# A change to a kernel

A Trainium2 kernel in raw Bass. Each change is traced through the code before it is run; then its result is given, and at the end why.

## The inputs

From the reference program:

~~~python
kernel_name = 'mk_seq_postln_d4_jaxref_r8_6eb67b'
~~~

The reference program's inputs, by name, type and shape:

~~~text
L0_attn_x: float32 [16, 256, 128]
L0_attn_Wq: float32 [128, 128]
L0_attn_bq: float32 [128]
L0_attn_Wk: float32 [128, 128]
L0_attn_bk: float32 [128]
L0_attn_Wv: float32 [128, 128]
L0_attn_bv: float32 [128]
L0_attn_Wo: float32 [128, 128]
L0_attn_bo: float32 [128]
L0_ffn_router_w: float32 [128, 8]
L0_ffn_w1: float32 [8, 128, 512]
L0_ffn_b1: float32 [8, 512]
L0_ffn_w2: float32 [8, 512, 128]
L0_ffn_b2: float32 [8, 128]
L1_attn_W: float32 [384, 128]
L1_attn_b: float32 [384]
L1_ffn_W_r: float32 [128, 128]
L1_ffn_W_k: float32 [128, 128]
L1_ffn_W_v: float32 [128, 128]
L1_ffn_mu_r: float32 [128]
L1_ffn_mu_k: float32 [128]
L2_attn_Wq: float32 [128, 128]
L2_attn_Wk: float32 [128, 128]
L2_attn_Wv: float32 [128, 128]
L2_attn_Wo: float32 [128, 128]
L2_ffn_W_r: float32 [128, 128]
L2_ffn_W_k: float32 [128, 128]
L2_ffn_W_v: float32 [128, 128]
L2_ffn_mu_r: float32 [128]
L2_ffn_mu_k: float32 [128]
L3_attn_W_q: float32 [128, 64]
L3_attn_W_k: float32 [128, 64]
L3_attn_W_v: float32 [128, 64]
L3_attn_W_o: float32 [64, 128]
L3_ffn_gate_w: float32 [16, 128]
L3_ffn_w1: float32 [16, 128, 512]
L3_ffn_w2: float32 [16, 512, 128]
~~~

## The kernel

This version passes the check below. Parts that the changes do not touch are left out, as marked.

~~~python
from contextlib import ExitStack
import numpy as np
import concourse.bass as bass
from concourse import mybir
P = 128
D = 128
SEQS = 16
S = 256
TILES = SEQS * S // P
HEADS = 16
DH = D // HEADS
SLOTS = 4
EPS = 1e-5
E0 = 8
# ... lines 15 to 19 left out
E3 = 16
# ... lines 21 to 30 left out
AX = mybir.AxisListType
# ... lines 32 to 35 left out
class Seq:
    def __init__(self, n, slot, least, turn):
        self.n, self.slot, self.least, self.turn = n, slot, least, turn
    def back(self, k):
        return self.n - (k if isinstance(self.n, int) else min(k, self.least))
# ... lines 41 to 58 left out
        self.res, self.res_sb = slots("res", [P, 2, D]), sem("res_sb" + name)
# ... lines 60 to 66 left out
def wait(eng, sem, n):
    if isinstance(n, int) and n <= 0:
        return
    eng.wait_ge(sem, n)
# ... lines 71 to 73 left out
def post_norm_stack(nc, x, mats, cols, rows, router0, pack0,
                    w_l3, wo_l3, gate, pack3, out):
    with ExitStack() as ctx:
        def sb(name, shape, dt=F32, at=ctx):
            return at.enter_context(nc.sbuf_tensor(name, shape, dt))
        def sem(name):
            return ctx.enter_context(nc.semaphore(name))
        xg = sb("xg", [P, TILES, D])
# ... lines 82 to 88 left out
        ident = sb("ident", [P, P])
        ident16 = sb("ident16", [P, P], BF16)
        ones = sb("ones", [P, P])
        upto = sb("upto", [P, 2, P])
# ... lines 93 to 103 left out
        res, res_sb, ln_x = every.res, every.res_sb, every.ln_x
# ... lines 105 to 107 left out
        EM = max(E0, E3)
        NG = GROUPS0 + 1
        LD = 64
# ... lines 111 to 117 stand in the diff
        base3 = sb("base3", [P, 2, E3])
        dump = sb("dump", [P, TILES])
        upto16 = sb("upto16", [P, P], BF16)
        ones16 = sb("ones16", [P, P], BF16)
# ... lines 122 to 127 left out
        lg = [sb(f"lg{i}", [P, 2, EM]) for i in range(2)]
        top = [sb(f"top{i}", [P, 2, 8]) for i in range(2)]
        topi = [sb(f"topi{i}", [P, 2, 8], U32) for i in range(2)]
# ... lines 131 to 137 stand in the diff
        gap = [sb(f"gap{i}", [P, 2, EM]) for i in range(2)]
        eg = [sb(f"eg{i}", [P, 2, EM]) for i in range(2)]
        place = [sb(f"place{i}", [P, 2, 2], U32) for i in range(SLOTS)]
# ... lines 141 to 147 stand in the diff
            mr = [sb(f"mr{i}", [P, 2, 2, HP], F32, mem) for i in range(2)]
            mp = [sb(f"mp{i}", [P, 2, 2, 3, HP], BF16, mem) for i in range(2)]
            mt = [sb(f"mt{i}", [6 * HP, S], BF16, mem) for i in range(2)]
# ... lines 151 to 160 left out
        p1 = psum("p1", [P, 512])
# ... lines 162 to 166 left out
        consts_v = sem("consts_v")
        w_in = sem("w_in")
# ... lines 169 to 196 left out
        o_rc2 = sem("o_rc2")
        o_nrm = sem("o_nrm")
        ont_ps = sem("ont_ps")
# ... lines 200 to 206 stand in the diff
        rows_moved = [sem(f"rows_moved{i}") for i in range(SLOTS)]
        xrt_ps, xrt_sb = sem("xrt_ps"), sem("xrt_sb")
        SPLITS = 16 * (2 * len(PAIRS) + 1)
# ... lines 210 to 215 left out
        def load_x(sp, q, done, normed):
# ... lines 217 to 225 left out
            wait_apart(sp, xt_ps, done + q.back(3), passed)
            sp.dma_start(xs[q.slot][:, :, :], xg[:, bass.ds(2 * q.n, 2), :]).then_inc(x_loaded[q.slot], 16)
        def transpose_x(pe, q, done):
            pe.wait_ge(x_loaded[q.slot], 16 * (done // SLOTS + q.turn + 1))
            pe.transpose(p0[:, 0:P], xs[q.slot][:, 0, :], ident[:, :])
            pe.transpose(p0[:, P:S], xs[q.slot][:, 1, :], ident[:, :]).then_inc(xt_ps, 1)
# ... lines 232 to 300 left out
        def heads_tensor(pe, a, g, causal, layer, routed):
            def half(stack, q, g, at_head):
                return stack[q.slot][HALF * g:HALF * g + HALF, at_head, :]
            def scores(qt, jt, qm, jm, u):
# ... lines 305 to 331 left out
                for e in range(2):
                    if qm:
                        keys = half(ks, qm, gm, 2 * bm + e)
                        queries = half(qs, qm, gm, 2 * bm + e)[:, qtile * P:qtile * P + P]
                        k0, k1 = (qtile * P, qtile * P + P) if causal else (0, S)
                        last_m = pe.matmul(mine[:, e * S + k0:e * S + k1], queries, keys[:, k0:k1],
                                           start=not causal, stop=e == 1 or not causal)
                    if qt:
                        keys = half(ks, qt, gt, 2 * bt + e)[:, ktile * P:ktile * P + P]
                        queries = half(qs, qt, gt, 2 * bt + e)
                        k0, k1 = (ktile * P, ktile * P + P) if causal else (0, S)
# ... lines 343 to 375 left out
            def between(at, j, u):
# ... lines 377 to 380 left out
                if j == 1 and (q := at(0)):
                    xq = xt[q.slot][:, 1:1 + S]
# ... lines 383 to 644 left out
        pt0, pt1, pm0, pm1, po0, po1 = (b[:, i, :] for b in (pt, pm, po) for i in range(2))
# ... lines 646 to 660 left out
        def single_tensor(pe, g, n):
            def step(at):
# ... lines 663 to 685 left out
                if (q := at(0)):
                    pe.wait_ge(xt_sb, g + q.n + 1)
                    wait(pe, kq_sb, 2 * q.n)
                    xq = xt[q.slot][:, 1:1 + S]
# ... lines 690 to 724 left out
        def single_vector(dve, n):
            def step(at):
                at = behind(at, 1)
                if (q := at(2)):
                    s = q.slot % 2
                    dve.wait_ge(e1_sb, 2 * (q.n + 1))
                    wait(dve, vn_sb, 2 * q.back(1))
                    nc.vector.reciprocal(inv1[s][:, :], sum1[s][:, :]).then_inc(inv1_sb, 1)
                if (q := at(1)):
                    s = q.slot % 2
                    dve.wait_ge(s1_ps, q.n + 1)
                    nc.vector.tensor_reduce(m1[s][:, :], (pt1, pm1)[s][:, :].rearrange("p (t k) -> p t k", t=2), AX.X,
                                            ALU.max).then_inc(s1_nb, 1)
                    dve.wait_ge(s1_nb, 2 * q.n + 1)
                    nc.vector.tensor_scalar(nb1[s][:, :], m1[s][:, :], -1.0 / D, None,
                                            ALU.mult).then_inc(s1_nb, 1)
                if (q := at(0)):
                    s = q.slot % 2
                    dve.wait_ge(v1_ps, q.n + 1)
                    wait(dve, vn_sb, 2 * (q.back(1)))
                    nc.vector.tensor_tensor(v1[s][:, :, :], pt0[:, 0:S].rearrange("p (t d) -> p t d", t=2),
                                            row("bv1").unsqueeze(1).to_broadcast([P, 2, D]), ALU.add).then_inc(v1_sb, 1)
                if (q := at(4)):
                    norm_apply(dve, q, n, bank=(po0, po1)[q.slot % 2])
                if (q := at(3)):
# ... lines 750 to 759 stand in the diff
            act.wait_ge(w_in, W_IN)
            act.wait_ge(consts_v, CONSTS_V)
            kinds = (("r1", "mr1"), ("m1", "mk1"), ("r2", "mr2"), ("m2", "mk2"))
# ... lines 763 to 767 left out
        def mixing_tensor(pe, a, g, n, layer):
            now = [mat(f"{w}{layer}") for w in "rm"]
            before = [w_before[:, 2 * layer - 2 + c, :] for c in range(2)]
# ... lines 771 to 797 left out
        def mixing_scalar(act, a, g, layer):
            def step(at):
                if (q := at(0)):
                    copy_xt(act, q, g)
                if (q := at(1)):
                    s = q.slot % 2
                    act.wait_ge(k_ps, a + q.n + 1)
                    wait(act, ka_sb, a + q.back(1))
                    nc.scalar.activation(kr[s][:, :], pt0[:, 0:S], ACT.Relu).then_inc(kr_sb, 1)
                    act.wait_ge(r_ps, a + q.n + 1)
                    wait(act, gv_sb, a + q.back(3))
# ... lines 809 to 811 left out
                    wait(act, vf_ps, a + q.back(1))
                    nc.scalar.activation(ka[s][:, :], kr[s][:, :], ACT.Square).then_inc(ka_sb, 1)
            sweep(act, 4, step)
        def mixing_vector(dve, a, n):
            def step(at):
                if (q := at(3)):
                    norm_apply(dve, q, n)
                if (q := at(2)):
                    s = q.slot % 2
                    dve.wait_ge(vf_ps, a + q.n + 1)
                    nc.vector.tensor_tensor(gv[s][:, :, :], pt1[:, 0:S].rearrange("p (t d) -> p t d", t=2),
                                            rs[q.slot][:, :, :], ALU.mult).then_inc(gv_sb, 1)
                    dve.wait_ge(gv_sb, a + q.n + 1)
                    nc.vector.tensor_tensor(res[q.slot][:, :, :], gv[s][:, :, :], xg[:, bass.ds(2 * q.n, 2), :],
                                            ALU.add).then_inc(res_sb, 1)
                    norm_stats(dve, q, n)
            sweep(dve, 4, step)
        def mixing_pool(pool, n):
            def step(at):
                if (q := at(2)):
# ... lines 832 to 855 stand in the diff
                    load_x(sp, q, g, n)
                if (q := at(6)):
                    wait_apart(sp, ln_x, 2 * (n + q.n + 1), passed)
                    sp.dma_start(xg[:, bass.ds(2 * q.n, 2), :], rows3[q.slot][:, :, 0:D]).then_inc(rows_moved[q.slot], 16)
            sweep(sp, 7, step)
        def linear_tensor(pe, g, n, a):
            logits, ranks = pm0[:, S:S + 2 * E3], pm1[:, S:S + 2 * E3]
            def step(far):
                at = behind(far, 1)
                if (q := far(0)):
                    wait(pe, xt_sb, g + q.n)
                    transpose_x(pe, q, g)
# ... lines 868 to 909 stand in the diff
                if (q := at(0)):
                    xq = xt[q.slot][:, 1:1 + S]
                    pe.wait_ge(xt_sb, g + q.n + 1)
                    wait(pe, qt3_sb, q.n)
                    wait(pe, vt3_sb, q.n)
                    pe.matmul(p1[:, 0:S], wl[:, 0:2, :].rearrange("p a b -> p (a b)"), xq,
# ... lines 916 to 932 stand in the diff
                    pe.wait_ge(xrt_sb, a + q.n + 1)
                    if at(1):
                        pe.wait_ge(zq_sb, at(1).n + 1)
                    wait(pe, lg_sb, a + q.n)
                    for t in range(2):
                        last = pe.matmul(logits[:, t * E3:t * E3 + E3], xrt[q.slot % 2][:, t * P:t * P + P], rw3[:, :],
# ... lines 939 to 941 left out
        def linear_scalar(act, g, a):
            def step(far):
                at = behind(far, 1)
                if (q := far(7)):
                    exp_gaps(act, q, a, E3)
                if (q := far(0)):
                    copy_xt(act, q, g)
# ... lines 949 to 955 stand in the diff
                    nc.scalar.copy(xrt[q.slot % 2][:, :], po0[:, S:2 * S]).then_inc(xrt_sb, 1)
                if (q := at(0)):
# ... lines 958 to 976 stand in the diff
                    if chosen is not None and (q := far(6)):
# ... lines 978 to 1038 stand in the diff
        def linear_pool(pool, n, a):
            def step(at):
                if (q := at(8)):
# ... lines 1042 to 1052 left out
        xs0 = nc.dram_tensor("sorted0", (E0 * ROOM0 + 8 * S, RW), F32).ap()
        yd0 = nc.dram_tensor("result0", (SPARE + 2 * SEQS * S, D), F32).ap()
        xs3 = nc.dram_tensor("sorted3", (E3 * CAP3 + SEQS * S, RW), F32).ap()
        yd3 = nc.dram_tensor("result3", (SPARE + SEQS * S, D), F32).ap()
        DUMP = E3 * CAP3
        lg_ps, lg_sb, seen_sb, top_sb, topi_sb, topf_sb = (sem(s) for s in (
            "lg_ps", "lg_sb", "seen_sb", "top_sb", "topi_sb", "topf_sb"))
        oh_sb, sel_sb, rank_ps, rank_sb, pick_sb, pl_sb = (sem(s) for s in (
# ... lines 1061 to 1066 stand in the diff
            s, k = q.slot % 2, a + q.n
            if part == 0:
                dve.wait_ge(lg_ps, k + 1)
                nc.vector.tensor_copy(lg[s][:, :, 0:E], bank.rearrange("p (t e) -> p t e", t=2)
                                      ).then_inc(lg_sb, 1)
            elif part == 1:
                wait_apart(dve, lg_sb, k + 1, passed)
                for t in range(2):
                    nc.vector.max(top[s][:, t, :], lg[s][:, t, 0:E]).then_inc(top_sb, 1)
            elif part == 2:
                for t in range(2):
                    wait_apart(dve, top_sb, 2 * k + 1 + t, passed)
                    nc.vector.max_index(topi[s][:, t, :], top[s][:, t, :], lg[s][:, t, 0:E]).then_inc(topi_sb, 1)
# ... lines 1080 to 1088 left out
            elif part == 5:
                dve.wait_ge(oh_sb, 4 * (k + 1))
                if choices == 2:
                    nc.vector.tensor_tensor(sel[q.slot][:, :, 0:E], oh[s][:, 0, :, 0:E], oh[s][:, 1, :, 0:E],
                                            ALU.add).then_inc(sel_sb, 1)
                else:
                    nc.vector.tensor_copy(sel[q.slot][:, :, 0:E], oh[s][:, 0, :, 0:E]).then_inc(sel_sb, 1)
                wait(dve, eg_sb, k - 1)
                for t in range(2):
                    nc.vector.tensor_scalar(gap[s][:, t, 0:E], lg[s][:, t, 0:E], top[s][:, t, 0:1], None,
                                            ALU.subtract).then_inc(gap_sb, 1)
        def put(dve, q, a, E, choices, base, bank, part):
            s, k = q.slot % 2, a + q.n
            sd = a // SEQS + k
            r = bank.rearrange("p (t e) -> p t e", t=2)
            both = pl[s][:, 0:2, :].rearrange("p a b -> p (a b)")
            w0 = 5 * k if choices == 2 else 5 * SEQS + 7 * q.n
            of_seq = bass.ds(2 * q.n, 2)
# ... lines 1107 to 1117 stand in the diff
                if part == 2:
                    dve.wait_ge(rank_ps, k + 1)
                    nc.vector.tensor_tensor(rank[s][:, :, 0:E], r, base[:, :, :], ALU.add).then_inc(rank_sb, 1)
                    dve.wait_ge(eg_sb, k + 1)
                    nc.vector.tensor_tensor(gs[s][:, :, 0:E], eg[s][:, :, 0:E], oh[s][:, 1, :, 0:E],
                                            ALU.mult).then_inc(wt_sb, 1)
                elif part == 3:
                    dve.wait_ge(rank_sb, k + 1)
                    for i in range(2):
                        nc.vector.tensor_tensor(pick[s][:, i, :, 0:E], oh[s][:, i, :, 0:E], rank[s][:, :, 0:E],
                                                ALU.mult).then_inc(pick_sb, 1)
                    dve.wait_ge(wt_sb, w0 + 1)
                    nc.vector.tensor_reduce(e2, gs[s][:, :, 0:E], AX.X, ALU.add).then_inc(wt_sb, 1)
                elif part == 4:
                    dve.wait_ge(pick_sb, 2 * (k + 1))
                    nc.vector.tensor_reduce(both, pick[s][:, :, :, 0:E], AX.X, ALU.add).then_inc(pl_sb, 1)
                    dve.wait_ge(wt_sb, w0 + 2)
                    nc.vector.tensor_scalar(sm[s][:, 1, :], e2, 1.0, None, ALU.add).then_inc(wt_sb, 1)
                elif part == 5:
# ... lines 1137 to 1140 left out
                    nc.vector.reciprocal(weight[:, of_seq, 0:1], sm[s][:, 1, :].unsqueeze(2)).then_inc(wt_sb, 1)
# ... lines 1142 to 1145 left out
            else:
                keep, lost, all_e, inv_e = (sm[s][:, i, :] for i in range(4))
                if part == 2:
                    dve.wait_ge(rank_ps, k + 1)
                    nc.vector.tensor_tensor(pick[s][:, 0, :, 0:E], oh[s][:, 0, :, 0:E], r,
                                            ALU.mult).then_inc(rank_sb, 1)
                    nc.vector.tensor_tensor(pick[s][:, 1, :, 0:E], oh[s][:, 0, :, 0:E], base[:, :, :],
                                            ALU.mult).then_inc(pick_sb, 1)
                    dve.wait_ge(eg_sb, k + 1)
                    nc.vector.tensor_reduce(all_e, eg[s][:, :, 0:E], AX.X, ALU.add).then_inc(wt_sb, 1)
                elif part == 3:
                    dve.wait_ge(rank_sb, k + 1)
                    dve.wait_ge(pick_sb, 2 * SEQS + q.n + 1)
                    nc.vector.tensor_reduce(both, pick[s][:, :, :, 0:E], AX.X, ALU.add).then_inc(pl_sb, 1)
                    dve.wait_ge(wt_sb, w0 + 1)
                    nc.vector.reciprocal(inv_e, all_e).then_inc(wt_sb, 1)
                elif part == 4:
                    dve.wait_ge(pl_sb, k + 1)
                    nc.vector.tensor_scalar(keep, pl[s][:, 0, :], float(CAP3), None, ALU.is_le).then_inc(wt_sb, 1)
                    nc.vector.scalar_tensor_tensor(pl[s][:, 2, :], pl[s][:, 0, :], float(CAP3), pl[s][:, 1, :],
                                                   ALU.min, ALU.add).then_inc(wt_sb, 1)
                elif part == 5:
                    dve.wait_ge(wt_sb, w0 + 4)
                    nc.vector.tensor_tensor(lost, pl[s][:, 2, :], dump[:, of_seq], ALU.subtract).then_inc(wt_sb, 1)
                    nc.vector.tensor_tensor(weight[:, of_seq, 0:1], inv_e.unsqueeze(2), keep.unsqueeze(2),
                                            ALU.mult).then_inc(wt_sb, 1)
                elif part == 6:
                    dve.wait_ge(wt_sb, w0 + 6)
                    nc.vector.tensor_tensor(pl[s][:, 3, :], lost, keep, ALU.mult).then_inc(wt_sb, 1)
                elif part == 7:
                    dve.wait_ge(wt_sb, w0 + 7)
                    wait(dve, scattered[q.slot], 64 * (SEQS // SLOTS) + 32 * q.turn)
# ... lines 1178 to 1189 stand in the diff
            pe.matmul(bank[:, E:2 * E], ones16[:, :], s[:, 0, 0:E], start=False, stop=False)
            pe.matmul(bank[:, E:2 * E], ones16[:, :], before, start=False, stop=True).then_inc(rank_ps, 1)
        def exp_gaps(act, q, a, E):
            s = q.slot % 2
            act.wait_ge(gap_sb, 2 * (a + q.n + 1))
            nc.scalar.activation(eg[s][:, :, 0:E], gap[s][:, :, 0:E], ACT.Exp).then_inc(eg_sb, 1)
        numbered = sem("numbered")
        def number(pool, q, a, ids):
            nc.gpsimd.tensor_scalar(ids, ids, float(SLOTS * S), None, ALU.add).then_inc(numbered, 1)
            wait_apart(pool, numbered, a + q.n + 1, passed)
        def scatter(pool, q, i, tile, rows):
            for t in range(2):
# ... lines 1202 to 1208 stand in the diff
        grp_i = sb("grp_i", [P, E0], I32)
        grp = sb("grp", [P, E0])
        cum = sb("cum", [P, E0])
        past = sb("past", [P, NG, E0])
        spent = sb("spent", [P, NG, E0])
# ... lines 1214 to 1219 left out
        count_ps, list_sb = sem("count_ps"), sem("list_sb")
        tails = sem("tails")
        LIST = 16
# ... lines 1223 to 1229 stand in the diff
                done[0] += 1
                ins.then_inc(list_sb, 1)
                dve.wait_ge(list_sb, done[0])
            v = nc.vector
            dve.wait_ge(count_ps, 1)
            chain(v.tensor_copy(count_i[:, :], p1[:, 0:E0]))
            chain(v.tensor_scalar(count_f[:, :], p1[:, 0:E0], float(S - 1), None, ALU.add))
# ... lines 1237 to 1239 left out
            chain(v.tensor_tensor_scan(cum[:, :], ones[:, 0:E0], grp[:, :], 0.0, ALU.mult, ALU.add))
            chain(v.tensor_tensor(past[:, :, :], cum[:, :].unsqueeze(1).to_broadcast([P, NG, E0]),
                                  iota_g[:, :].unsqueeze(2).to_broadcast([P, NG, E0]), ALU.is_le))
            chain(v.tensor_reduce(g_e[:, :], past[:, :, :], AX.X, ALU.add))
            chain(v.tensor_tensor(spent[:, :, :], past[:, :, :], grp[:, :].unsqueeze(1).to_broadcast([P, NG, E0]),
# ... lines 1245 to 1418 left out
        def combine_vector(dve, a, choices, got, then=None):
            def step(at):
# ... lines 1421 to 1428 left out
                if (q := at(2)):
# ... lines 1430 to 1432 left out
                    if choices == 2:
                        for t in range(2):
                            nc.vector.scalar_tensor_tensor(part[q.slot % 2][:, t:t + 1, :], yr[q.slot][:, t, 0:1, :],
                                                           wrow[q.slot][:, t, 0:1], src[:, t:t + 1, :],
                                                           ALU.mult, ALU.add).then_inc(part_sb, 1)
                        dve.wait_ge(part_sb, 2 * (q.n + 1))
                        src = part[q.slot % 2][:, :, :]
                    for t in range(2):
                        last = nc.vector.scalar_tensor_tensor(mixed.res[q.slot][:, t:t + 1, :],
                                                              yr[q.slot][:, t, choices - 1:choices, :],
                                                              wrow[q.slot][:, t, choices - 1:choices],
                                                              src[:, t:t + 1, :], ALU.mult, ALU.add)
                    last.then_inc(mixed.res_sb, 1)
                    norm_stats(dve, q, a, mixed)
            sweep(dve, 12 if then else 5, step)
        def store_out(sp, n):
            def then(at):
                if (q := at(6)):
                    sp.wait_ge(mixed.ln_x, 2 * (n + q.n + 1))
                    sp.dma_start(out[bass.ds(2 * q.n, 2)].rearrange("t p d -> p t d"),
                                 xg[:, bass.ds(2 * q.n, 2), :]).then_inc(out_done, 16)
            combine_sync(sp, n, 1, yd3, OUTS0 + OUTS3, 7, then)
            sp.wait_ge(out_done, 16 * SEQS)
        def load_x_combined(sp, g):
            def then(at):
                if (q := at(4)):
# ... lines 1459 to 1465 stand in the diff
            sp.dma_start(xg[:, 0:2 * FIRST, :], x[0:2 * FIRST].rearrange("t p d -> p t d")).then_inc(x_first, 16)
            sp.dma_start(wm[:, :, :], mats.rearrange("p (m d) -> p m d", d=D)).then_inc(w_in, 16)
            heads_sync(sp, 0, 0, 0, True)
            sp.wait_ge(consts, CONSTS)
            sp.dma_start(xs0[E0 * ROOM0:E0 * ROOM0 + 8 * S, :].rearrange("(e p r) d -> p e (r d)", p=P, e=8),
                         zt[:, 0:2 * RW].unsqueeze(1).to_broadcast([P, 8, 2 * RW])).then_inc(zeroed, 16)
            list_tails(sp, range(E0 // 2))
            experts_sync(sp, 0, True)
            sp.dma_start(xs3[0:E3 * CAP3, :].rearrange("n d -> (n d)").rearrange("(e p k) -> p e k", p=P, e=E3),
                         zt[:, :].unsqueeze(1).to_broadcast([P, E3, CAP3 * RW // P])).then_inc(zeroed, 16)
            sp.dma_start(yd3[SPARE:SPARE + SEQS * S, :].rearrange("n d -> (n d)").rearrange("(e p k) -> p e k", p=P, e=SEQS),
                         zt[:, 0:2 * D].unsqueeze(1).to_broadcast([P, SEQS, 2 * D])).then_inc(zeroed, 16)
# ... lines 1478 to 1485 left out
        def _(pe):
            pe.wait_ge(w_in, W_IN)
            pe.wait_ge(consts, CONSTS)
            pe.wait_ge(consts_v, CONSTS_V)
            pe.matmul(po0[:, 0:3 * D], ones[0:1, :], row1[:, :], start=True, stop=True)
            by_half(po1[:, 0:2], ident[:, :], cv[:, 0:2]).then_inc(rows_ps, 1)
# ... lines 1492 to 1500 left out
            experts_tensor(pe, NG, CAP3, E3)
        @block.scalar
        def _(act):
            act.dma_start(cv[:, :], cols).then_inc(w_in, 16)
# ... lines 1505 to 1514 stand in the diff
            list_tails(act, range(E0 // 2, E0))
            mixing_weights(act)
            experts_scalar(act, 0, S, NG, True)
# ... lines 1518 to 1522 left out
            experts_scalar(act, NG, CAP3, E3, False)
        @block.vector
        def _(dve):
            for i in range(SLOTS):
# ... lines 1527 to 1532 stand in the diff
                                    AX.XY, ALU.add).then_inc(consts_v, 1)
            dve.wait_ge(consts_v, CONSTS_V - SLOTS - 4)
            nc.vector.tensor_scalar(max_row[:, :], max_row[:, :], float(np.uint32(0x3F803F80).view(np.float32)), None,
                                    ALU.mult).then_inc(consts_v, 1)
            dve.wait_ge(consts_v, CONSTS_V - SLOTS - 3)
            for i in range(SLOTS):
                nc.vector.tensor_copy(ks[i][:, :, :].rearrange("p h k -> p (h k)").bitcast(F32),
                                      max_row[:, :].to_broadcast([P, HP * S // 2])).then_inc(consts_v, 1)
            dve.wait_ge(w_in, W_IN)
            for name in ("q0", "q2"):
                nc.vector.tensor_scalar(mat(name), mat(name), float(DH) ** -0.5, None, ALU.mult).then_inc(consts_v, 1)
            nc.vector.tensor_scalar(omu[:, :], cv[:, COLS.index("mr1"):COLS.index("mr1") + 4], -1.0, 1.0,
                                    ALU.mult, ALU.add).then_inc(consts_v, 1)
            dve.wait_ge(rows_ps, 1)
            for i in range(len(ROWS)):
                nc.vector.tensor_copy(rowb[:, i, :], po0[:, i * D:i * D + D]).then_inc(rows_sb, 1)
            nc.vector.tensor_scalar(bias[:, 0:1], po1[:, 0:1], float(DH) ** -0.5, None, ALU.mult).then_inc(rows_sb, 1)
            nc.vector.tensor_copy(bias[:, 1:2], po1[:, 1:2]).then_inc(rows_sb, 1)
            dve.wait_ge(rows_sb, SPREAD)
            dve.wait_ge(consts_v, CONSTS_V)
# ... lines 1553 to 1669 left out
~~~

## The check

Each version is built for the chip and then run in the instruction-level simulator with its race detector on. The run must end, and the outputs must be finite and agree with the reference within bounds. A version can fail by a data race, a semaphore race, a deadlock, NaN or inf, wrong values, a read of memory that it has not written, or a refusal by the build. The simulator fills memory that was never written with NaN and refuses most reads of bytes that still belong to an earlier tile.

## Change 1, to the kernel above

~~~diff
--- before.py
+++ after.py
@@ -111,7 +111,8 @@
         rw0 = sb("rw0", [P, E0])
         rw3 = sb("rw3", [P, E3])
         wl = sb("wl", [P, 3, LD])
-        wo = sb("wo", [P, D])
+        OW = D + 1
+        wo = sb("wo", [P, OW])
         iota_e = sb("iota_e", [P, EM])
         iota_g = sb("iota_g", [P, NG])
         base0 = sb("base0", [P, 2, E0])
@@ -131,7 +132,7 @@
         topf = [sb(f"topf{i}", [P, 2, 8]) for i in range(2)]
         oh = [sb(f"oh{i}", [P, 2, 2, EM]) for i in range(2)]
         sel = [sb(f"sel{i}", [P, 2, EM], BF16) for i in range(SLOTS)]
-        seen = [sb(f"seen{i}", [P, EM], BF16) for i in range(SLOTS)]
+        seen = [sb(f"seen{i}", [P, 2, EM], BF16) for i in range(SLOTS)]
         rank = [sb(f"rank{i}", [P, 2, EM]) for i in range(2)]
         pick = [sb(f"pick{i}", [P, 2, 2, EM]) for i in range(2)]
         pl = [sb(f"pl{i}", [P, 4, 2]) for i in range(2)]
@@ -141,7 +142,6 @@
         weight = sb("weight", [P, TILES, 2])
         sm = [sb(f"sm{i}", [P, 4, 2]) for i in range(2)]
         gs = [sb(f"gs{i}", [P, 2, EM]) for i in range(2)]
-        run = [sb(f"run{i}", [P, EM]) for i in range(2)]
         with ExitStack() as mem:
             ex = [sb(f"ex{i}", [P, 4, S], F32, mem) for i in range(2)]
             mx = [sb(f"mx{i}", [P, 2, 2, HP], F32, mem) for i in range(2)]
@@ -200,7 +200,7 @@
         ont_sb = sem("ont_sb")
         y_ps = sem("y_ps")
         xb_sb = sem("xb_sb")
-        W_IN = 16 * 8 + 16
+        W_IN = 16 * 8
         FIRST = 2
         CONSTS = 21
         cleared = sem("cleared")
@@ -750,10 +750,10 @@
                     norm_stats(dve, q, n, bank=(po0, po1)[q.slot % 2])
             return step
         with ExitStack() as mem:
+            gv = [sb(f"gv{i}", [P, 2, D], F32, mem) for i in range(2)]
             rs = [sb(f"rs{i}", [P, 2, D], F32, mem) for i in range(SLOTS)]
             kr = [sb(f"kr{i}", [P, S], F32, mem) for i in range(2)]
             ka = [sb(f"ka{i}", [P, S], F32, mem) for i in range(2)]
-            gv = [sb(f"gv{i}", [P, 2, D], F32, mem) for i in range(2)]
         mix_w, r_ps, k_ps = sem("mix_w"), sem("r_ps"), sem("k_ps")
         r_sb, kr_sb, ka_sb, vf_ps, gv_sb = sem("r_sb"), sem("kr_sb"), sem("ka_sb"), sem("vf_ps"), sem("gv_sb")
         def mixing_weights(act):
@@ -832,24 +832,21 @@
                     norm_rstd(pool, q, n)
             sweep(pool, 4, step)
         with ExitStack() as mem:
-            tok = [sb(f"tok{i}", [P, 2, 2, LD], F32, mem) for i in range(SLOTS)]
+            tok = [sb(f"tok{i}", [P, 2, LD], F32, mem) for i in range(SLOTS)]
             am = [sb(f"am{i}", [P, 3, P], F32, mem) for i in range(2)]
-            zq = [sb(f"zq{i}", [P, 2, LD], F32, mem) for i in range(2)]
-            den = [sb(f"den{i}", [P, 2], F32, mem) for i in range(2)]
-            den2 = [sb(f"den2_{i}", [P, 2], F32, mem) for i in range(2)]
-            inv3 = [sb(f"inv3_{i}", [P, 2], F32, mem) for i in range(SLOTS)]
-            o3 = [sb(f"o3_{i}", [P, 2, LD], F32, mem) for i in range(2)]
-            ot3 = [sb(f"ot3_{i}", [P, P], F32, mem) for i in range(2)]
+            den2 = [sb(f"den2_{i}", [P, 2, 1], F32, mem) for i in range(2)]
+            inv3 = [sb(f"inv3_{i}", [P, 2, 1], F32, mem) for i in range(SLOTS)]
             qt3 = [sb(f"qt3_{i}", [P, S], F32, mem) for i in range(2)]
+            zo = [sb(f"zo{i}", [P, S], F32, mem) for i in range(2)]
             vt3 = [sb(f"vt3_{i}", [P, S], F32, mem) for i in range(2)]
             lowt = [sb(f"lowt{i}", [P, S], F32, mem) for i in range(2)]
-            low = [sb(f"low{i}", [P, S], F32, mem) for i in range(2)]
+            low = [sb(f"low{i}", [P, 2 * LD], F32, mem) for i in range(2)]
             elt = [sb(f"elt{i}", [P, S], F32, mem) for i in range(2)]
-            el = [sb(f"el{i}", [P, S], F32, mem) for i in range(2)]
+            el = [sb(f"el{i}", [P, 2 * LD], F32, mem) for i in range(2)]
         t3_ps, tok_ps, low_sb, el_sb, qt3_sb, vt3_sb, tok_sb = (sem(s) for s in (
             "t3_ps", "tok_ps", "low_sb", "el_sb", "qt3_sb", "vt3_sb", "tok_sb"))
         a3_ps, z3_ps, am_sb, zq_sb, den_sb = (sem(s) for s in ("a3_ps", "z3_ps", "am_sb", "zq_sb", "den_sb"))
-        o3_ps, o3_sb, ot3_ps, ot3_sb, y3_ps = (sem(s) for s in ("o3_ps", "o3_sb", "ot3_ps", "ot3_sb", "y3_ps"))
+        ot3_ps, ot3_sb, y3_ps = (sem(s) for s in ("ot3_ps", "ot3_sb", "y3_ps"))
         def linear_sync(sp, g, n):
             def step(at):
                 if (q := at(0)):
@@ -868,42 +865,35 @@
                 if (q := at(2)):
                     s = q.slot % 2
                     pe.wait_ge(am_sb, 2 * (q.n + 1))
-                    wait(pe, o3_sb, q.n)
+                    wait(pe, ot3_sb, q.n)
                     if far(6):
                         pe.wait_ge(xrt_sb, a + far(6).n + 1)
-                    k0, k1 = tok[q.slot][:, 0, 1, :], tok[q.slot][:, 1, 1, :]
-                    pe.matmul(po0[:, 0:LD], am[s][:, 0, :], k0, start=True, stop=True)
-                    pe.matmul(po0[:, LD:2 * LD], am[s][:, 1, :], k0, start=True, stop=False)
-                    pe.matmul(po0[:, LD:2 * LD], am[s][:, 2, :], k1, start=False, stop=True).then_inc(o3_ps, 1)
+                    pe.matmul(po0[0:LD, 0:S], tok[q.slot][:, 0, :], am[s][:, 0:2, :].rearrange("p a b -> p (a b)"),
+                              start=True, stop=False)
+                    pe.matmul(po0[0:LD, P:S], tok[q.slot][:, 1, :], am[s][:, 2, :],
+                              start=False, stop=True).then_inc(ot3_ps, 1)
                 if (q := at(1)):
                     s = q.slot % 2
                     pe.wait_ge(qt3_sb, q.n + 1)
                     pe.wait_ge(vt3_sb, q.n + 1)
                     wait(pe, am_sb, 2 * q.n)
-                    pe.matmul(pt1[:, 0:S], vt3[s][LD:P, 0:P], qt3[s][LD:P, :], start=True, stop=True)
-                    pe.matmul(pt1[:, S:S + P], vt3[s][LD:P, P:S], qt3[s][LD:P, P:S], start=True, stop=True).then_inc(a3_ps, 1)
+                    pe.matmul(pt1[:, 0:S], vt3[s][0:LD, 0:P], qt3[s][0:LD, :], start=True, stop=True)
+                    pe.matmul(pt1[:, S:S + P], vt3[s][0:LD, P:S], qt3[s][0:LD, P:S],
+                              start=True, stop=True).then_inc(a3_ps, 1)
                     pe.wait_ge(tok_sb, q.n + 1)
                     wait(pe, zq_sb, q.n)
                     if far(6):
                         pe.wait_ge(lg_sb, a + far(6).n + 1)
-                    k0, k1 = tok[q.slot][:, 0, 1, :], tok[q.slot][:, 1, 1, :]
-                    pe.matmul(pm0[:, 0:LD], upto[:, 0, :], k0, start=True, stop=True)
-                    pe.matmul(pm0[:, LD:2 * LD], upto[:, 1, :], k0, start=True, stop=False)
-                    pe.matmul(pm0[:, LD:2 * LD], upto[:, 0, :], k1, start=False, stop=True).then_inc(z3_ps, 1)
+                    pe.matmul(pm0[0:LD, 0:S], tok[q.slot][:, 0, :], upto[:, :, :].rearrange("p a b -> p (a b)"),
+                              start=True, stop=False)
+                    pe.matmul(pm0[0:LD, P:S], tok[q.slot][:, 1, :], upto[:, 0, :],
+                              start=False, stop=True).then_inc(z3_ps, 1)
                 if (q := far(7)):
-                    if far(4):
-                        pe.wait_ge(res_sb, n + far(4).n + 1)
                     ranks_tensor(pe, q, a, E3, ranks)
-                if (q := at(2)):
-                    pe.wait_ge(o3_sb, q.n + 1)
-                    wait(pe, ot3_sb, q.n)
-                    wait(pe, res_sb, n + q.n)
-                    pe.transpose(po1[:, 0:P], o3[q.slot % 2][:, :, :].rearrange("p t d -> p (t d)"),
-                                 ident[:, :]).then_inc(ot3_ps, 1)
                 if (q := far(5)):
                     pe.wait_ge(ln_x, 2 * (n + q.n + 1))
                     if at(2):
-                        pe.wait_ge(o3_sb, at(2).n + 1)
+                        pe.wait_ge(ot3_sb, at(2).n + 1)
                     wait(pe, xrt_sb, a + q.n)
                     pe.transpose(po0[:, S:S + P], rows3[q.slot][:, 0, 0:D], ident[:, :])
                     pe.transpose(po0[:, S + P:2 * S], rows3[q.slot][:, 1, 0:D], ident[:, :]).then_inc(xrt_ps, 1)
@@ -916,17 +906,15 @@
                               start=True, stop=True).then_inc(t3_ps, 1)
                     wait(pe, tok_sb, q.n)
                     for t in range(2):
-                        last = pe.matmul(pt0[:, t * P:t * P + P], xq[:, t * P:t * P + P],
-                                         wl[:, 1:3, :].rearrange("p a b -> p (a b)"), start=True, stop=True)
+                        last = pe.matmul(pt0[:, t * LD:t * LD + LD], xq[:, t * P:t * P + P], wl[:, 2, :],
+                                         start=True, stop=True)
                     last.then_inc(tok_ps, 1)
                 if (q := at(2)):
                     pe.wait_ge(ot3_sb, q.n + 1)
+                    pe.wait_ge(zq_sb, q.n + 1)
                     wait(pe, res_sb, n + q.n)
-                    if far(7):
-                        pe.wait_ge(rank_sb, a + far(7).n + 1)
-                    for t in range(2):
-                        last = pe.matmul((pm1, po1)[t][:, t * P:t * P + P], ot3[q.slot % 2][t * LD:t * LD + LD, :],
-                                         wo[t * LD:t * LD + LD, :],
+                    for t in range(2):
+                        last = pe.matmul(po1[:, t * OW:t * OW + OW], zo[q.slot % 2][:, t * P:t * P + P], wo[:, :],
                                          start=True, stop=True)
                     last.then_inc(y3_ps, 1)
                 if (q := far(5)):
@@ -949,7 +937,7 @@
                 if (q := at(2)):
                     act.wait_ge(ot3_ps, q.n + 1)
                     wait(act, y3_ps, q.back(1))
-                    nc.scalar.copy(ot3[q.slot % 2][:, :], po1[:, 0:P]).then_inc(ot3_sb, 1)
+                    nc.scalar.copy(zo[q.slot % 2][LD:P, :], po0[0:LD, 0:S]).then_inc(ot3_sb, 1)
                 if (q := far(5)):
                     act.wait_ge(xrt_ps, a + q.n + 1)
                     wait(act, lg_ps, a + q.back(1))
@@ -958,19 +946,20 @@
                     s = q.slot % 2
                     act.wait_ge(t3_ps, q.n + 1)
                     wait(act, a3_ps, q.back(1))
-                    nc.scalar.copy(vt3[s][LD:P, :], p1[0:LD, 0:S]).then_inc(vt3_sb, 1)
+                    nc.scalar.copy(vt3[s][0:LD, :], p1[LD:P, 0:S]).then_inc(vt3_sb, 1)
                     wait(act, el_sb, 2 * q.back(1))
-                    nc.scalar.activation(lowt[s][LD:P, :], p1[LD:P, 0:S], ACT.Relu, scale=-1.0).then_inc(low_sb, 1)
+                    nc.scalar.activation(lowt[s][0:LD, :], p1[0:LD, 0:S], ACT.Relu, scale=-1.0).then_inc(low_sb, 1)
                     act.wait_ge(tok_ps, q.n + 1)
-                    nc.scalar.activation(low[s][:, :], pt0[:, 0:S], ACT.Relu, scale=-1.0).then_inc(low_sb, 1)
+                    nc.scalar.activation(low[s][:, :], pt0[:, 0:2 * LD], ACT.Relu, scale=-1.0).then_inc(low_sb, 1)
                     act.wait_ge(low_sb, 2 * q.n + 1)
                     wait(act, tok_sb, q.back(1))
-                    nc.scalar.activation(elt[s][LD:P, :], lowt[s][LD:P, :], ACT.Exp, scale=-1.0).then_inc(el_sb, 1)
+                    nc.scalar.activation(elt[s][0:LD, :], lowt[s][0:LD, :], ACT.Exp, scale=-1.0).then_inc(el_sb, 1)
                     act.wait_ge(low_sb, 2 * q.n + 2)
                     nc.scalar.activation(el[s][:, :], low[s][:, :], ACT.Exp, scale=-1.0).then_inc(el_sb, 1)
             sweep(act, 8, step)
         def linear_vector(dve, n, a):
             logits, ranks = pm0[:, S:S + 2 * E3], pm1[:, S:S + 2 * E3]
+            y3 = po1[:, 0:2 * OW].rearrange("p (t c) -> p t c", t=2)
             def step(far):
                 at = behind(far, 1)
                 def routing(chosen, placed):
@@ -978,61 +967,52 @@
                         choose(dve, q, a, E3, 1, logits, chosen)
                     if placed is not None and (q := far(7)):
                         put(dve, q, a, E3, 1, base3, ranks, placed)
-                routing(0, None)
-                if (q := at(2)):
-                    s = q.slot % 2
-                    dve.wait_ge(o3_ps, q.n + 1)
-                    dve.wait_ge(den_sb, 3 * q.n + 3)
-                    nc.vector.tensor_tensor(o3[s][:, :, :], po0[:, 0:2 * LD].rearrange("p (t d) -> p t d", t=2),
-                                            inv3[q.slot][:, :].unsqueeze(2).to_broadcast([P, 2, LD]),
-                                            ALU.mult).then_inc(o3_sb, 1)
-                routing(1, 0)
+                routing(0, 0)
                 if (q := at(1)):
                     s = q.slot % 2
                     dve.wait_ge(a3_ps, q.n + 1)
+                    wait(dve, y3_ps, q.back(1))
                     nc.vector.tensor_tensor(am[s][:, 0:2, :], pt1[:, 0:S].rearrange("p (a b) -> p a b", a=2),
                                             upto[:, :, :], ALU.mult).then_inc(am_sb, 1)
                     nc.vector.tensor_tensor(am[s][:, 2, :], pt1[:, S:S + P], upto[:, 0, :], ALU.mult).then_inc(am_sb, 1)
-                routing(2, 1)
+                routing(1, 1)
                 if (q := at(1)):
                     dve.wait_ge(z3_ps, q.n + 1)
-                    nc.vector.tensor_tensor(zq[s][:, :, :], pm0[:, 0:2 * LD].rearrange("p (t d) -> p t d", t=2),
-                                            tok[q.slot][:, :, 0, :], ALU.mult).then_inc(zq_sb, 1)
-                routing(3, 2)
-                if (q := at(1)):
-                    dve.wait_ge(zq_sb, q.n + 1)
-                    nc.vector.tensor_reduce(den[s][:, :], zq[s][:, :, :], AX.X, ALU.add).then_inc(den_sb, 1)
-                routing(4, 3)
-                if (q := at(1)):
-                    dve.wait_ge(den_sb, 3 * q.n + 1)
-                    nc.vector.tensor_scalar(den2[s][:, :], den[s][:, :], 1e-6, None, ALU.max).then_inc(den_sb, 1)
-                routing(None, 4)
-                if (q := at(1)):
-                    dve.wait_ge(den_sb, 3 * q.n + 2)
-                    nc.vector.reciprocal(inv3[q.slot][:, :], den2[s][:, :]).then_inc(den_sb, 1)
+                    nc.vector.tensor_tensor(zo[s][0:LD, :], pm0[0:LD, 0:S], qt3[s][0:LD, :],
+                                            ALU.mult).then_inc(zq_sb, 1)
+                routing(2, 2)
                 if (q := at(0)):
                     s = q.slot % 2
                     dve.wait_ge(el_sb, 2 * q.n + 1)
-                    nc.vector.scalar_tensor_tensor(qt3[s][LD:P, :], p1[LD:P, 0:S], 0.0, elt[s][LD:P, :], ALU.max,
+                    nc.vector.scalar_tensor_tensor(qt3[s][0:LD, :], p1[0:LD, 0:S], 0.0, elt[s][0:LD, :], ALU.max,
                                                    ALU.add).then_inc(qt3_sb, 1)
-                routing(5, 5)
+                routing(3, 3)
                 if (q := at(0)):
                     dve.wait_ge(el_sb, 2 * q.n + 2)
-                    nc.vector.scalar_tensor_tensor(tok[q.slot][:, :, :, :].rearrange("p a b c -> p (a b c)"),
-                                                   pt0[:, 0:S], 0.0, el[s][:, :], ALU.max, ALU.add).then_inc(tok_sb, 1)
-                routing(None, 6)
+                    nc.vector.scalar_tensor_tensor(tok[q.slot][:, :, :].rearrange("p a c -> p (a c)"),
+                                                   pt0[:, 0:2 * LD], 0.0, el[s][:, :], ALU.max, ALU.add).then_inc(tok_sb, 1)
+                routing(4, 4)
                 if (q := at(3)):
                     wait(dve, xrt_ps, a + q.back(3))
                     wait(dve, rows_moved[q.slot], 32 * (SEQS // SLOTS) + 16 * q.turn)
                     wait(dve, scattered[q.slot], 64 * (SEQS // SLOTS) + 32 * q.turn)
                     norm_apply(dve, q, n, rows=rows3[q.slot])
+                routing(None, 5)
+                if (q := at(2)):
+                    s = q.slot % 2
+                    dve.wait_ge(y3_ps, q.n + 1)
+                    nc.vector.tensor_scalar(den2[s][:, :, :], y3[:, :, D:OW], 1e-6, None, ALU.max).then_inc(den_sb, 1)
+                routing(5, 6)
+                if (q := at(2)):
+                    dve.wait_ge(den_sb, 2 * q.n + 1)
+                    nc.vector.reciprocal(inv3[q.slot][:, :, :], den2[s][:, :, :]).then_inc(den_sb, 1)
                 routing(None, 7)
                 if (q := at(2)):
-                    dve.wait_ge(y3_ps, q.n + 1)
-                    for t, bank in ((0, pm1), (1, po1)):
-                        last = nc.vector.tensor_tensor(res[q.slot][:, t:t + 1, :],
-                                                       bank[:, t * P:t * P + P].unsqueeze(1),
-                                                       xg[:, bass.ds(2 * q.n + t, 1), :], ALU.add)
+                    dve.wait_ge(den_sb, 2 * q.n + 2)
+                    for t in range(2):
+                        last = nc.vector.scalar_tensor_tensor(res[q.slot][:, t:t + 1, :], y3[:, t:t + 1, 0:D],
+                                                              inv3[q.slot][:, t, :], xg[:, bass.ds(2 * q.n + t, 1), :],
+                                                              ALU.mult, ALU.add)
                     last.then_inc(res_sb, 1)
                     norm_stats(dve, q, n)
             sweep(dve, 8, step)
@@ -1061,6 +1041,7 @@
             "oh_sb", "sel_sb", "rank_ps", "rank_sb", "pick_sb", "pl_sb"))
         gap_sb, eg_sb, wt_sb, place_sb = (sem(s) for s in (
             "gap_sb", "eg_sb", "wt_sb", "place_sb"))
+        sel2_sb = sem("sel2_sb")
         zeroed = sem("zeroed")
         scattered = [sem(f"scattered{i}") for i in range(SLOTS)]
         def choose(dve, q, a, E, choices, bank, part):
@@ -1107,11 +1088,11 @@
             if part == 0:
                 dve.wait_ge(seen_sb, sd + 1)
                 dve.wait_ge(sel_sb, k + 1)
-                nc.vector.tensor_tensor(run[s][:, 0:E], seen[q.slot][:, 0:E], sel[q.slot][:, 0, 0:E],
+                nc.vector.tensor_tensor(seen[q.slot][:, 1, 0:E], seen[q.slot][:, 0, 0:E], sel[q.slot][:, 0, 0:E],
                                         ALU.add).then_inc(sel2_sb, 1)
             elif part == 1:
                 dve.wait_ge(sel2_sb, k + 1)
-                nc.vector.tensor_tensor(seen[(q.slot + 1) % SLOTS][:, 0:E], run[s][:, 0:E],
+                nc.vector.tensor_tensor(seen[(q.slot + 1) % SLOTS][:, 0, 0:E], seen[q.slot][:, 1, 0:E],
                                         sel[q.slot][:, 1, 0:E], ALU.add).then_inc(seen_sb, 1)
             elif choices == 2:
                 e2 = sm[s][:, 0, :]
@@ -1178,12 +1159,18 @@
                     nc.vector.tensor_tensor(place[q.slot][:, 0, :], pl[s][:, 3, :], dump[:, of_seq],
                                             ALU.add).then_inc(place_sb, 1)
         def count_from_zero():
-            nc.vector.memset(seen[0][:, :], 0.0).then_inc(seen_sb, 1)
+            nc.vector.memset(seen[0][:, 0, :], 0.0).then_inc(seen_sb, 1)
         def ranks_tensor(pe, q, a, E, bank):
             pe.wait_ge(sel_sb, a + q.n + 1)
             pe.wait_ge(seen_sb, a // SEQS + a + q.n + 1)
             wait(pe, rank_sb, a + q.n)
-            s, before = sel[q.slot], seen[q.slot][:, 0:E]
+            s, before = sel[q.slot], seen[q.slot][:, 0, 0:E]
+            if E == E3:
+                pe.wait_ge(sel2_sb, a + q.n + 1)
+                pe.matmul(bank, upto16[:, :], s[:, :, :].rearrange("p t e -> p (t e)"), start=True, stop=False)
+                pe.matmul(bank, ones16[:, :], seen[q.slot][:, :, :].rearrange("p t e -> p (t e)"),
+                          start=False, stop=True).then_inc(rank_ps, 1)
+                return
             pe.matmul(bank[:, 0:E], upto16[:, :], s[:, 0, 0:E], start=True, stop=False)
             pe.matmul(bank[:, 0:E], ones16[:, :], before, start=False, stop=True)
             pe.matmul(bank[:, E:2 * E], upto16[:, :], s[:, 1, 0:E], start=True, stop=False)
@@ -1202,7 +1189,6 @@
                 pool.indirect_dma_start(
                     out=rows, out_offset=bass.IndirectOffsetOnAxis(ap=place[q.slot][:, i, t:t + 1], axis=0),
                     in_=tile[:, t, :], in_offset=None).then_inc(scattered[q.slot], 16)
-        sel2_sb = sem("sel2_sb")
         count_f = sb("count_f", [P, E0])
         count_i = sb("count_i", [P, E0], I32)
         up_i = sb("up_i", [P, E0], I32)
@@ -1223,7 +1209,7 @@
         def list_tensor(pe):
             pe.wait_ge(seen_sb, SEQS + 1)
             pe.wait_ge(lg_sb, SEQS)
-            pe.matmul(p1[:, 0:E0], ones16[:, :], seen[0][:, 0:E0], start=True, stop=True).then_inc(count_ps, 1)
+            pe.matmul(p1[:, 0:E0], ones16[:, :], seen[0][:, 0, 0:E0], start=True, stop=True).then_inc(count_ps, 1)
         def list_vector(dve):
             done = [0]
             def chain(ins):
@@ -1459,7 +1445,7 @@
                     load_x(sp, q, g, "mixed")
             combine_sync(sp, 0, 2, yd0, OUTS0, 5, then)
         N = SEQS
-        CONSTS_V = 3 * SLOTS + 3 + SLOTS + 3
+        CONSTS_V = 3 + 3 * SLOTS + 3 + SLOTS + 3
         block = ctx.enter_context(nc.Block())
         @block.sync
         def _(sp):
@@ -1505,10 +1491,9 @@
             act.dma_start(row1[:, :], rows).then_inc(w_in, 16)
             act.dma_start(rw0[:, :], router0).then_inc(w_in, 16)
             act.dma_start(rw3[:, :], gate).then_inc(w_in, 16)
-            act.dma_start(wl[:, 1:3, :], w_l3[:, 0:2 * LD].rearrange("p (m d) -> p m d", d=LD)).then_inc(w_in, 16)
-            act.dma_start(wl[:, 0, :], w_l3[:, 2 * LD:]).then_inc(w_in, 16)
-            for t in range(2):
-                act.dma_start(wo[t * LD:t * LD + LD, :], wo_l3).then_inc(w_in, 16)
+            act.dma_start(wl[:, 0:3:2, :], w_l3[:, 0:2 * LD].rearrange("p (m d) -> p m d", d=LD)).then_inc(w_in, 16)
+            act.dma_start(wl[:, 1, :], w_l3[:, 2 * LD:]).then_inc(w_in, 16)
+            act.dma_start(wo[LD:P, 0:D], wo_l3).then_inc(w_in, 16)
             act.dma_start(xg[:, 2 * FIRST:, :], x[2 * FIRST:].rearrange("t p d -> p t d")).then_inc(x_in, 16)
             heads_scalar(act, 0, 0, False, True)
             act.wait_ge(consts, CONSTS)
@@ -1527,6 +1512,8 @@
                 nc.vector.memset(va[i][:, :, :, DH:DH + 1], 1.0).then_inc(consts_v, 1)
                 nc.vector.memset(va[i][:, :, :, DH + 1:], 0.0).then_inc(consts_v, 1)
                 nc.vector.memset(xt[i][:, 0:1], 0.0).then_inc(consts_v, 1)
+            for t, v in ((wo[0:LD, 0:D], 0.0), (wo[0:LD, D:OW], 1.0), (wo[LD:P, D:OW], 0.0)):
+                nc.vector.memset(t, v).then_inc(consts_v, 1)
             dve.wait_ge(consts, 2)
             nc.vector.tensor_scalar(minus_id[:, :], ident16[:, :], -1.0, None, ALU.mult).then_inc(consts_v, 1)
             nc.vector.tensor_reduce(max_row[:, :], ident[:, :].rearrange("p (g r) -> p g r", g=2)[:, :, MAX_AT:MAX_AT + 3 * DH:DH],
~~~

### Trace

1. Hunks in order.
 - `wo` becomes [P, 129]. `seen` gains a tile axis and `run` goes. `W_IN` goes from 144 to 128.
 - `gv` is allocated first in the mixing block. The linear block gets smaller `tok`, `low` and `el`, and a new `zo`; `zq`, `den`, `o3` and `ot3` go.
 - PE: po0[0:64, 0:256] holds the transposed output, pm0[0:64, 0:256] the transposed running sum, and po1[:, 0:258] the product. The transpose and the `res_sb` wait before ranks go.
 - ACT: copies to zo[64:128]; `vt3`, `lowt` and `elt` move to partitions 0:64.
 - DVE: new order of routing parts, `zo` product, `den2`, `inv3`, fused residual.
 - Routing: `sel2_sb` is created earlier, `seen[...][:, 1]` replaces `run`, and ranks for E3 use two matmuls.
 - `CONSTS_V` gains 3; `wl` and `wo` loads change; three memsets are added.

2. Start-up counts. Loads on `w_in`: wm on SP, then cv, row1, rw0, rw3, wl, wl, wo on ACT. That is 8 × 16 = 128, equal to `W_IN`. `CONSTS_V` = 3+12+3+4+3 = 25. DVE increments: 12 memsets, 3 new (15), minus_id 16, max_row 17. The wait `CONSTS_V - SLOTS - 4` is 17. Scaling makes 18 (wait 18), four copies 22, q0/q2 24, omu 25. The wo load covers [64:128, 0:128]; the memsets cover the other three rectangles, so nothing overlaps. PE waits for both totals at its start.

3. Are the projections still the right ones? Call the blocks of `w_l3` A, B, C. Before: wl[1]=A, wl[2]=B, wl[0]=C; p1 low half C, high half A; tok held A and B. Now `wl[:, 0:3:2, :]` gives wl[0]=A and wl[2]=B, and wl[1]=C. p1[0:64]=A feeds lowt, elt and qt3; p1[64:128]=C feeds vt3; tok is B alone. Each old role is kept, and the a3 operands both start at partition 0.

4. Algebra. pm0[d, i] = sum over j of tok0[j, d]·upto[j, i], plus tok1 with upto[:, 0] on columns 128:256. It is the transpose of the old sum. po0 likewise uses am planes 0 and 1 with tok0 and plane 2 with tok1. zo rows 0:64 are sum × query and rows 64:128 the output. Multiplying by `wo` gives 128 output columns and column 128 as the denominator. It is clamped at 1e-6, inverted, and multiplied before xg is added. The old result follows, up to rounding. Both accumulating groups open with start over 0:256 and add over 128:256 right afterwards. The flags clear bits and the second matmul adds where they are set (the Trainium skill's PSUM page), and `stop` has no effect on hardware.

5. Banks, at step i, with far(k) as item i-k and at(k) taken as item i-k-1; `behind` is left out.
 - po0: the ot3 matmul waits `ot3_sb` ≥ i-3 and `xrt_sb` for item i-6; the xrt transposes wait `ot3_sb` ≥ i-2. ACT is the only reader.
 - pm0: z waits `zq_sb` ≥ n and `lg_sb` for item i-6; logits wait `zq_sb` for at(1).
 - po1: y waits `res_sb` ≥ n+q.n, incremented after the second residual read; the den2 read precedes it on DVE.
 - pm1: the removed wait protected y's tile 0 there. y no longer uses pm1, and ranks still wait `rank_sb`, incremented by the reader of `r`.
 These accesses stay apart.

6. `zo` reuse. DVE writes zo[s][0:64] for item n after `y3_ps` ≥ n-1, so item n-2 has been read. ACT writes zo[64:128] under the same bound. PE reads after `ot3_sb` and `zq_sb` reach q.n+1. qt3 now has a second reader, DVE at item n; the next write to that slot is item n+2, which waits `el_sb`, behind PE's `zq_sb` wait for item n. Its read follows `z3_ps`, and PE had waited `qt3_sb` ≥ n+1. `s` in the zo line comes from the earlier at(1) block; routing keeps its own names.

7. Does the order block? Take i=10.
 - DVE routing(0,0) takes lg of item 4 (logits from PE step 9) and seen of item 3.
 - am of item 8 waits `y3_ps` ≥ 7: item 6's y is PE step 9, needing res of items ≤5, DVE step 8.
 - PE z of item 8 needs `lg_sb` of item 4, already given. Ranks of item 3 need `sel2_sb` from part 0, before DVE waits `rank_ps` in part 2.
 - ACT copies po0 for item 7 after `y3_ps` ≥ 6. PE y of item 7 follows, then DVE den2.
 - qt3 of item 9 needs t3, which follows xrt of item 5, whose norm_apply was DVE step 9.
 At i=3, y of item 0 needs `res_sb` ≥ n, all from the previous phases. At i=18, item 15's y is served; at i=22 only routing of item 15 remains. No cycle appears.

8. `den_sb` now has two increments per item: waits 2q.n+1 and 2q.n+2 match. All eight put parts and six choose parts still run once in ascending order, and part 6 follows part 5.

9. Ranks for E3: EM=16, so both flattened operands are [128, 32]. Tile 1 gets upto·sel1 + ones·(seen0+sel0), the former three terms. Counts per partition stay at 32 or below, exact in bf16. `seen[slot][:, 1]` is rewritten four items later, after DVE waited that item's `rank_ps`. Slice 0 is cleared for item 0 and written by part 1 for later items. The ranks for E0 read only slice 0.

10. Aliased bytes, both blocks from one base. Mixing: gv 0–2048, rs to 6144, kr to 8192, ka to 10240. Linear: tok 0–2048, am to 5120, den2 and inv3, qt3 to about 7.2K, zo to 9.3K, vt3 to 11.3K, then the rest. Could ACT overwrite rs or gv that DVE still reads for mixing item 15? Only DVE writes below about 7.2K; ACT starts at zo, above rs. PE's ka reads precede `t3_ps`, `z3_ps` and `ot3_ps`, which guard vt3 and zo. DVE's qt3 write over kr follows `el_sb`, after ACT's last Square in a FIFO queue. In mixing itself, rs and ka shift over older attention buffers; their writes wait `r_ps`, `k_ps` and `vf_ps`, but the tails of the earlier phases are left out.

11. Legality. The fused residual has one PSUM input, a [P,1] scalar and an SBUF tensor; 129 columns fit a bank; ACT's move of 64 partitions from 0 to 64 starts on quadrants; the memset at 64 likewise. DVE writes `zo`, `den2`, `inv3` and `res` in fp32 to SBUF. Semaphore names fall by two, and the linear block's memory shrinks.

12. Forecast: no certain fault stands. The riskiest new access is the product in po1 reading two halves of `zo` from two engines; `pe.wait_ge(ot3_sb, q.n + 1)` with `pe.wait_ge(zq_sb, q.n + 1)` closes it. What remains is the shifted aliasing of mixing buffers against phases left out. A pass is expected.

Verdict before the run: it passes the check (chance of passing: 83 in 100).

### Result

The version passed the check. It also gave the right result on a Trainium2 chip.

## Why change 1 passed

A near version failed with a data race:

~~~text
RaceCondition: Single-core race (core 0)
WRITE(vt3_0) without proper synchronization with prior op READ(gv1) which is DVE instruction #2281, but this WRITE is only synchronized with DVE instructions through #2272.
Prior Instruction I-19378 : DVE TensorTensor wait:S[gv_sb]>=32 out=[dt.float32@res3_set:[[256, 128], [1, 256]]] in=[dt.float32@gv1_set:[[256, 128], [1, 256]], dt.float32@xg_set+3840:[[4096, 128], [1, 256]]] op=AluOpType.add  update:S[res_sb]++1
Current Instruction I-14441 : ACT TensorCopy wait:S[t3_ps]>=1 out=[dt.float32@vt3_0_set:[[256, 64], [1, 256]]] in=[dt.float32@p1_set+32768:[[512, 64], [1, 256]]]  update:S[vt3_sb]++1
~~~

From that version to this one:

~~~diff
--- before.py
+++ after.py
@@ -751,8 +751,8 @@
             return step
         with ExitStack() as mem:
+            gv = [sb(f"gv{i}", [P, 2, D], F32, mem) for i in range(2)]
             rs = [sb(f"rs{i}", [P, 2, D], F32, mem) for i in range(SLOTS)]
             kr = [sb(f"kr{i}", [P, S], F32, mem) for i in range(2)]
             ka = [sb(f"ka{i}", [P, S], F32, mem) for i in range(2)]
-            gv = [sb(f"gv{i}", [P, 2, D], F32, mem) for i in range(2)]
         mix_w, r_ps, k_ps = sem("mix_w"), sem("r_ps"), sem("k_ps")
         r_sb, kr_sb, ka_sb, vf_ps, gv_sb = sem("r_sb"), sem("kr_sb"), sem("ka_sb"), sem("vf_ps"), sem("gv_sb")
@@ -837,6 +837,6 @@
             den2 = [sb(f"den2_{i}", [P, 2, 1], F32, mem) for i in range(2)]
             inv3 = [sb(f"inv3_{i}", [P, 2, 1], F32, mem) for i in range(SLOTS)]
+            qt3 = [sb(f"qt3_{i}", [P, S], F32, mem) for i in range(2)]
             zo = [sb(f"zo{i}", [P, S], F32, mem) for i in range(2)]
-            qt3 = [sb(f"qt3_{i}", [P, S], F32, mem) for i in range(2)]
             vt3 = [sb(f"vt3_{i}", [P, S], F32, mem) for i in range(2)]
             lowt = [sb(f"lowt{i}", [P, S], F32, mem) for i in range(2)]
~~~

The place that could most easily break is memory shared by the mixing and linear blocks, both opened with `with ExitStack() as mem:`. ACT enters the linear phase while DVE still works on mixing item 15: its first `vt3` copy waits only for `t3_ps` ≥ 1, which says nothing of DVE's last read of `gv`.

In unpadded bytes per partition, `tok` takes 2048, `am` 3072, `den2` and `inv3` 48, and `qt3` and `zo` 2048 each, so `vt3_0` starts at 9264. In the near version `rs`, `kr` and `ka` came first, so `gv1` lay at 9216 to 10240, under `vt3_0`. The message names that pair: `gv_sb` ≥ 32 is 16 + 15 + 1, item 15, against the ACT copy at `t3_ps` ≥ 1.

Allocating `gv` first puts it at 0 to 2048, under `tok`, which only DVE writes, after its own wait for the `res_sb` increment of the last `gv` read. `vt3_0` now lies over `ka1`; its use by PE is in left-out lines, likely before the matmul that raises `t3_ps`. The Trainium skill's TensorE page has matmuls complete in program order.

The rule, that a write over aliased bytes needs an order after their last reader, comes from the message. In the passing kernel before the change `gv` was also last, but ACT's `ot3` copy over it waited for `ot3_ps`, which followed DVE's `o3_sb`.

The trace in hindsight. The forecast was right. Step 10 decided it: it laid out both blocks, asked whether ACT could overwrite `rs` or `gv` still read for mixing item 15, and closed it with the fact that only DVE writes below about 7.2K (7216 bytes unpadded). That is the near version's fault. The sums in steps 2, 7 and 8 recount correctly: `W_IN` 128, `CONSTS_V` 25, two `den_sb` increments per item. Step 10 rests on left-out lines for the PE reads of `ka` and the tails of the earlier phases, and step 5 leaves `behind` unprinted. The pass settles, for the simulator's check, the doubt that step 12 left over the shifted mixing buffers; the separate chip run gave the right result.

To carry over. When a change resizes or reorders buffers in scopes that share a base address, recompute the byte ranges and check, for each new overlap, that the first writer of the later phase is ordered after the last reader of the earlier one, above all where they run on different engines.
